# A change to a kernel

A Trainium2 kernel in raw Bass. Each change is traced through the code before it is run; then its result is given, and at the end why.

## The inputs

From the reference program:

~~~python
kernel_name = 'mk_gnn_resnorm_d2_gnn_r32_673f43'
_drawn_inputs = setup_inputs
def setup_inputs(seed: int=0):
    np.random.seed(seed)
    _w = jnp.asarray
    def _rec_inputs():
        import jax
        import jax.numpy as jnp
        _gk = jax.random.key(seed)
        x = 0.5001 + 0.2887 * jax.random.normal(jax.random.fold_in(_gk, 1), (3125, 128), jnp.float32)
        _s = jax.random.randint(jax.random.fold_in(_gk, 2), (50000,), 0, 3125, jnp.int32)
        _d = jax.random.randint(jax.random.fold_in(_gk, 3), (50000,), 0, 3125, jnp.int32)
        _loop = jnp.arange(3125, dtype=jnp.int32)
        src = jnp.concatenate([_s, _d, _loop])
        dst = jnp.concatenate([_d, _s, _loop])
        _o = jnp.argsort(dst, stable=True)
        src = src[_o]
        dst = dst[_o]
        edge_type_9 = jax.random.randint(jax.random.fold_in(_gk, 12), (103125,), 0, 9, jnp.int32)
        return (x, src, dst, edge_type_9)
    x, src, dst, edge_type_9 = _rec_inputs()
    def _L0_gnn_setup():
        import jax, jax.numpy as jnp
        import numpy as np
        N_NODES = 50000
        HIDDEN = 128
        N_REL = 9
        N_LAYERS = 3
        N_EDGES = 18750
        key = jax.random.key(seed)
        k1, k2, k3, k4, k5 = jax.random.split(key, 5)
        edge_index = jax.random.randint(k1, (2, N_EDGES), 0, N_NODES, dtype=jnp.int64 if jax.config.jax_enable_x64 else jnp.int32)
        edge_type = jax.random.randint(k2, (N_EDGES,), 0, N_REL, dtype=edge_index.dtype)
        embeddings = jax.random.uniform(k3, (N_NODES, HIDDEN), dtype=jnp.float32)
        weights = jax.random.uniform(k4, (N_LAYERS, N_REL, HIDDEN, HIDDEN), dtype=jnp.float32)
        biases = jax.random.uniform(k5, (N_LAYERS, N_REL, HIDDEN), dtype=jnp.float32)
        return {'edge_index': edge_index, 'edge_type': edge_type, 'embeddings': embeddings, 'weights': weights, 'biases': biases}
    _L0_gnn_all = _L0_gnn_setup()
    _L0_gnn_in = {k: v for k, v in _L0_gnn_all.items() if k in ('weights', 'biases')}
    del _L0_gnn_all
    def _L1_gnn_setup():
        import jax, jax.numpy as jnp
        import numpy as np
        N_NODES = 1250
        N_EDGES = 20000
        D_FEAT = 128
        key = jax.random.key(seed)
        k1, k2, k3, k4 = jax.random.split(key, 4)
        x = jax.random.normal(k1, (N_NODES, D_FEAT), dtype=jnp.float32)
        beta = jax.random.uniform(k2, (1,), dtype=jnp.float32)
        row = jax.random.randint(k3, (N_EDGES,), 0, N_NODES)
        col = (row + 1 + jax.random.randint(k4, (N_EDGES,), 0, N_NODES - 1)) % N_NODES
        edge_index = jnp.stack([row, col]).astype(jnp.int64)
        return {'x': x, 'beta': beta, 'edge_index': edge_index}
    _L1_gnn_all = _L1_gnn_setup()
    _L1_gnn_in = {k: v for k, v in _L1_gnn_all.items() if k in ('beta',)}
    del _L1_gnn_all
    return {'x': x, 'src': src, 'dst': dst, 'edge_type_9': edge_type_9, 'L0_gnn_weights': _L0_gnn_in['weights'], 'L0_gnn_biases': _L0_gnn_in['biases'], 'L1_gnn_beta': _L1_gnn_in['beta']}
def setup_inputs(seed=0):
    import zlib
    import numpy as np
    out = dict(_drawn_inputs(seed))
    spreads = {}
    factors = {}
    for name, (base, spread) in spreads.items():
        noise = np.random.default_rng([zlib.crc32(name.encode()), seed]).standard_normal(out[name].shape)
        drawn = base * np.exp(spread * noise) if base else spread * noise
        out[name] = jnp.asarray(drawn.astype(out[name].dtype))
    for name, factor in factors.items():
        out[name] = (out[name] * factor).astype(out[name].dtype)
    return out
~~~

## The kernel

This version passes the check below. Parts that the changes do not touch are left out, as marked.

~~~python
from contextlib import ExitStack
import concourse.bass as bass
from concourse import mybir
F32 = mybir.dt.float32
BF16 = mybir.dt.bfloat16
F16 = mybir.dt.float16
I32 = mybir.dt.int32
I16 = mybir.dt.int16
ALU = mybir.AluOpType
ACT = mybir.ActivationFunctionType
AX = mybir.AxisListType
P = 128
U = 8
HALF = 4
RB = 102
GR = 62
BODY = 24
PAIRS = 24
SLOTS = 4
BIG = 1.0e30
EPS = 1e-05
X0 = 6
KR = 28
KS = 14
ROW_BIT = 15
DIGIT = 11
def gnn_program(nc, x, src, dst, edge_type, weights, biases, beta, out):
    N, D = x.shape
    E = src.shape[0]
    L, R = weights.shape[0], weights.shape[1]
    NB = -(-N // P)
    NP = NB * P
    LAST = N - (NB - 1) * P
    RF = R * D
    ET = -(-E // (P * U)) * U
    FULL = E // ET
    REST = E - FULL * ET
    assert D == P and FULL == P - 1
    MB = -(-N // RB)
    NK = MB + 1
    PAD_ROW = MB * RB
    NT = -(-((E + MB * (P - 1)) // P) // BODY) * BODY
    TURNS = NT // BODY
    KW = NT + BODY
    GT = -(-E // P)
    LAP = MB - 1
    ROUNDS = GT // GR
    assert GT + LAP <= NT and ROUNDS * GR == GT and GR >= LAP + BODY and NT % PAIRS == 0 and PAIRS % SLOTS == 0
    SLOT_SHIFT = 16
    SLOT_MUL = -(-(1 << SLOT_SHIFT) // GR)
    assert GT * SLOT_MUL < 1 << 24 and all(t * SLOT_MUL >> SLOT_SHIFT == t // GR for t in range(GT))
    HN = -(-MB // SLOTS)
    TC = -(-NT // P)
    PW = P + 32
    SLO = [max(0, P * c - 32) for c in range(TC)]
    SHI = [min(GT, P * c + P) for c in range(TC)]
    assert LAP <= 32
    CP = 304
    EP = ET - CP
    HW = NT // 2
    ROW_SHIFT = 19
    ROW_MUL = -(-(1 << ROW_SHIFT) // RB)
    BLOCK_SHIFT = 10
    NINTH_SHIFT = 13
    NINTH_MUL = -(-(1 << NINTH_SHIFT) // R)
    JB = 5
    JOINT_MUL = -(-(1 << BLOCK_SHIFT) // JB)
    assert PAD_ROW * ROW_MUL < 1 << 24 and all(n * ROW_MUL >> ROW_SHIFT == n // RB for n in range(PAD_ROW + 1))
    assert all(n * NINTH_MUL >> NINTH_SHIFT == n // R for n in range(P % R * (R * NP // P) + P))
    assert all(b * JOINT_MUL >> BLOCK_SHIFT == b // JB for b in range(NB))
    assert CP <= REST and EP % KR == 0 and KR % KS == 0 and HW <= 512 and NT <= 1 << DIGIT
    assert BODY % PAIRS == 0 and BODY % U == 0 and U == 2 * SLOTS and ET <= KW and NT % SLOTS == 0
    assert R * NP < 1 << ROW_BIT and RB <= P and ROW_BIT + 7 <= 2 * DIGIT and NB % JB == 0 and PAD_ROW <= NP
    G3 = 3 * D
    XC = RF // G3
    XU = 5
    XB = 3
    XQ = NB * XC
    assert NB % XU == 0 and RF % G3 == 0
    XN = NB // XU
    BANKS = -(-NP // 512)
    assert BANKS == 7
    WIDTH = [min(512, NP - 512 * c) for c in range(BANKS)]
    CG = NB // JB
    CW = JB * RB
    assert CG <= 8 - XB and CW <= 512 and SLOTS * D <= 512
    CB = 10
    CR = 5
    CTURNS = -(-NT // CB)
    CQ = CTURNS * CB
    assert (L - 1) * TURNS < CTURNS < L * TURNS and CB % CR == 0 and CQ + CR < KW
    PARTS = [[] for _ in range(BODY)]
    for n in range(CG * CB):
        PARTS[n * BODY // (CG * CB)].append((n // CG, n % CG))
    BL = 3
    SC = BL * P
    CHUNKS = -(-NB // BL)
    SB = [min(BL, NB - BL * c) for c in range(CHUNKS)]
    SR = [min(P, MB * RB - P * (BL * c + n - 1)) for c, n in enumerate(SB)]
    SW = [P * (n - 1) + w for n, w in zip(SB, SR)]
    SK = CHUNKS * NB
    JL = 5
    SLICES = SK // JL
    VW = D + 1
    assert NB % JL == 0 and SC <= 512 and BL * VW <= 512 and SR[-1] >= LAST
    assert all(w == P for w in SR[:-1]) and SB[-1] == 1
    TO_TURN, TO_TOP, TO_SHIFT, LEAD = 2, 3, 5, NB + 7
    TO_PV, TO_OUT = LEAD + 2, LEAD + 4
    RING = 38
    assert RING >= TO_PV + 2
    table = nc.dram_tensor("scattered_edges", (P * NT, 1), I32, kind="Internal").ap()
    xt = nc.dram_tensor("x_of_type", (R * NP, D), F32, kind="Internal").ap()
    counts = nc.dram_tensor("edge_counts", (NB, P, NP), F32, kind="Internal").ap()
    absent = nc.dram_tensor("edge_absent", (NB, P, NP), BF16, kind="Internal").ap()
    with ExitStack() as ctx:
        def sb(name, shape, dt=F32):
            return ctx.enter_context(nc.sbuf_tensor(name, shape, dt))
        def sem(name):
            return ctx.enter_context(nc.semaphore(name))
# ... lines 120 to 128 left out
        iota_w = sb("iota_w", [P, RB])
        steps_down = sb("steps_down", [P, CG * P], F16)
        x0st = sb("x0st", [P, X0 - 2, 3 * D])
        arrays = sb("arrays", [P, 9, KW])
        gix, b7, tab = (arrays[:, n, :].bitcast(I32) for n in (0, 2, 3))
        rowf, wide, blk, key1, key2 = (arrays[:, n, :] for n in (1, 4, 5, 6, 7))
        blkt = arrays[:, 8, :].bitcast(I32)
        endcol = sb("endcol", [P, 1])
        ends = sb("ends", [P, MB], I32)
        betab = sb("betab", [P, 1])
        big = sb("big", [P, 1])
# ... lines 140 to 149 left out
        REGION = 26900
        region = sb("region", [P, REGION])
        used = [0]
        def part(words, dt=F32):
            a = region[:, used[0]:used[0] + words]
            used[0] += words
            assert used[0] <= REGION, used[0]
            return a if dt == F32 else a.bitcast(dt)
        eq = part(NK * ET // 2, BF16).rearrange("p (b t) -> p b t", b=NK)
        cum = part(NK * ET // 2, I16).rearrange("p (b t) -> p b t", b=NK)
        pay = part(CP * 2, I32).rearrange("p (t w) -> p t w", w=2)
        iota_s = part(NT // 2, F16)
        used[0] = MB * D
        cols = part(EP * 4)
        oh_q = part(KR * P, F16).rearrange("p (u d q) -> p u d q", u=KR, d=2)
        oh_s = part(KR * NT // 2, F16).rearrange("p (u s) -> p u s", u=KR)
        hot_q = part(KR * P // 2, F16).rearrange("p (u q) -> p u q", u=KR)
        pick = part(TC * PW).rearrange("p (c g) -> p c g", c=TC)
        wordt = part(TC * P)
        assert used[0] <= NK * ET
        keyb = blk[:, 0:ET // 2].bitcast(BF16)
        pos, posi, word = key1[:, 0:ET], blkt[:, 0:ET], key2[:, 0:ET].bitcast(I32)
        most = max(CP, EP)
        tmps = (blk[:, 0:most], wide[:, 0:most], rowf[:, 0:most], tab[:, 0:most].bitcast(F32))
        srci, dsti, typei = key1[:, 0:ET].bitcast(I32), key2[:, 0:ET].bitcast(I32), b7[:, 0:ET]
        used[0] = 0
        hn = part(MB * D)
        grow = part(GR * D)
        xst = part(XU * RF).rearrange("p (u w) -> p u w", u=XU)
        gpair = xst.rearrange("p u w -> p (u w)")[:, 0:NT].bitcast(I32)
        cl = part(CR * CG * P // 2, F16).rearrange("p (u w) -> p u w", u=CR)
        cr = part(CR * CW // 2, F16).rearrange("p (u w) -> p u w", u=CR)
        stage = part(NB * RB)
        mkst = part(NB * RB // 2, BF16)
        used[0] = 0
        unit = part(NP).rearrange("p (b d) -> p b d", b=NB)
        hA = part(NP)
        ring = part(RING * SC).rearrange("p (u w) -> p u w", u=RING)
        mk = part(3 * JL * SC // 2, BF16).rearrange("p (u j w) -> p u j w", u=3, j=JL)
        run = part(2 * SC).rearrange("p (u w) -> p u w", u=2)
        shift = part(2 * SC).rearrange("p (u w) -> p u w", u=2)
        spread = part(SC)
        ct = arrays[:, :, :].rearrange("p a w -> p (a w)")[:, 0:3 * JL * SC].rearrange("p (u j w) -> p u j w", u=3, j=JL)
        fin = wsb[:, :, :].rearrange("p r d -> p (r d)")[:, 0:NP].rearrange("p (b d) -> p b d", b=NB)
        ltri = oh[:, 0, :]
        shiftw = oh[:, 1, :]
        spots = x0st[:, :, :].rearrange("p u w -> p (u w)").bitcast(I32)
        slot_at, tile_due = spots[:, 0:NT], spots[:, NT:NT + NT // SLOTS]
        spare = oh[:, 2:8, :].rearrange("p u d -> p (u d)")
        x0 = [x0st[:, q, :] for q in range(X0 - 2)] + [spare[:, 0:G3], spare[:, G3:2 * G3]]
        iota_r = iota_w[:, 0:RB]
        ps = ctx.enter_context(nc.psum_tensor("ps", [P, 8, 512], F32))
        lane_r = ps[:, 5, 0:RB]
        lane_h = ps[:, 5, RB:RB + CG * P // 2].bitcast(F16)
        assert RB + CG * P // 2 <= 512
        s_edges = sem("s_edges")
        s_const = sem("s_const")
# ... lines 207 to 236 left out
        s_co = sem("s_co")
        s_ct = sem("s_ct")
        s_cz = sem("s_cz")
        s_cc = sem("s_cc")
        s_cm = sem("s_cm")
        s_cst = sem("s_cst")
        s_pl = sem("s_pl")
        s_un = sem("s_un")
# ... lines 245 to 263 left out
        block = ctx.enter_context(nc.Block())
        def values_of(eng, a, k, most, n, least=0):
            return nc.values_load_multi_w_load_instructions(
                a[0:1, bass.ds(k * n, n)], engines=[eng.engine], min_val=least, max_val=most)[1]
        def sums_at(k):
            return nc.values_load_multi_w_load_instructions(
                blkt[0:1, bass.ds(k * SLOTS, SLOTS)], engines=[mybir.EngineType.DVE], min_val=0, max_val=(MB - 1) * D,
                skip_runtime_bounds_check_because="blkt holds D times a group from 0 to MB - 1, made in this program")[1]
        def slots_at(k):
            return nc.values_load_multi_w_load_instructions(
                slot_at[0:1, bass.ds(k * PAIRS, PAIRS)], engines=[mybir.EngineType.PE], min_val=0, max_val=(GR - 1) * D,
                skip_runtime_bounds_check_because="slot_at holds D times a tile's number modulo GR, made in this program")[1]
        def reg_wait(eng, s, value):
            eng.wait_ge(s, value)
            eng.nop(nofuse=True)
        @block.vector
        def _(dve):
            steps = [0]
            def step(ins, mark=None):
                steps[0] += 1
                ins.then_inc(s_d, 1)
                dve.wait_ge(s_d, steps[0])
                if mark:
                    marks[mark] = steps[0]
# ... lines 288 to 343 left out
                def term(b):
                    nc_.scalar_tensor_tensor(out=tmps[b % 3][:, 0:n], in0=cum[:, b, lo:lo + n],
                                             scalar=off[:, b:b + 1], in1=eq[:, b, lo:lo + n],
                                             op0=ALU.add, op1=ALU.mult).then_inc(s_d, 1)
                    steps[0] += 1
# ... lines 349 to 390 left out
            def halves(n):
                return slice(n * HW, (n + 1) * HW)
            def plan(k):
# ... lines 394 to 423 left out
                else:
                    c = k - 13
                    w = min(P, NT - P * c)
                    nc_.tensor_scalar(pick[0:w, c, 0:SHI[c] - SLO[c]], iota_s[0:w, SLO[c]:SHI[c]], tilecol[0:w, c:c + 1],
                                      None, ALU.is_equal)
            MIDWAY = range(8, 8 + 2 * (13 + TC), 2)
            for t in range(EP):
                k = t % KR
                q, c = (cols[:, 4 * t + n:4 * t + n + 1] for n in range(2))
                if t >= KR and t % KS == 0:
                    dve.wait_ge(s_put, (t - KR) // KS + 1)
                nc_.tensor_scalar(hot_q[:, k, :], iota_s[:, 0:P], q, None, ALU.is_equal).then_inc(s_hot, 1)
                nc_.tensor_scalar(oh_s[:, k, :], iota_s, c, None, ALU.is_equal).then_inc(s_cell, 1)
                if t % 8 == 4 and t // 8 in MIDWAY:
                    plan(MIDWAY.index(t // 8))
            step(nc_.memset(hn[0:RB, :], 0.0))
# ... lines 440 to 449 left out
            def load_lanes(l):
                dve.wait_ge(s_ln, 1 + l)
            def one_hot(t):
                ins = nc_.tensor_scalar(oh[:, t % U, 0:RB], iota_r, rowf[:, t % NT:t % NT + 1], None, ALU.is_equal)
                if t % SLOTS == SLOTS - 1:
                    ins.then_inc(s_oh, 1)
            def cell_hots(q):
                nc_.tensor_scalar(cl[:, q % CR, :], lane_h, key1[:, q:q + 1], None, ALU.is_equal)
                nc_.tensor_scalar(cr[:, q % CR, :], lane_h[:, 0:CW], key2[:, q:q + 1], None, ALU.is_equal).then_inc(s_co, 1)
            dve.wait_ge(s_srt, 16)
            g, v, w = gpair[:, 0:NT], blk[:, 0:NT].bitcast(I32), tab[:, 0:NT]
# ... lines 461 to 471 left out
            step(nc_.tensor_scalar(g, g, (1 << ROW_BIT) - 1, None, ALU.bitwise_and))
            step(nc_.tensor_scalar(g, g, float(R * NP - 1), None, ALU.min))
            nc_.tensor_copy(rowf[:, NT:KW], rowf[:, 0:BODY])
            step(nc_.tensor_scalar(v, g, 7, None, ALU.arith_shift_right))
            step(nc_.tensor_scalar(w, g, P - 1, None, ALU.bitwise_and))
# ... lines 477 to 485 left out
            step(nc_.scalar_tensor_tensor(out=key2[:, 0:NT], in0=v, scalar=float(RB), in1=rowf[:, 0:NT],
                                          op0=ALU.mult, op1=ALU.add))
            step(nc_.tensor_scalar(wide[:, 0:NT], rowf[:, 0:NT], 0.0, 10000.0, ALU.min, ALU.mult))
            step(nc_.tensor_tensor(key2[:, 0:NT], key2[:, 0:NT], wide[:, 0:NT], ALU.add))
            step(nc_.tensor_scalar(wide[:, 0:NT], rowf[:, 0:NT], RB - 0.5, 10000.0, ALU.is_gt, ALU.mult))
            step(nc_.tensor_tensor(key2[:, 0:NT], key2[:, 0:NT], wide[:, 0:NT], ALU.add))
            nc_.memset(key2[:, NT:KW], -10000.0)
            nc_.memset(key1[:, NT:KW], 0.0)
            step(nc_.tensor_scalar(v, node, P - 1, None, ALU.bitwise_and))
            step(nc_.scalar_tensor_tensor(out=key1[:, 0:NT], in0=w, scalar=float(P), in1=v,
                                          op0=ALU.mult, op1=ALU.add))
            load_lanes(0)
            for q in range(CR - 1):
                cell_hots(q)
            def take_tiles(l, i, cells):
                first = NT * l
                for u in range(BODY):
                    n, t = divmod(u, SLOTS)
                    if t == 0:
                        bs = sums_at(i * (BODY // SLOTS) + n)
                        dve.wait_ge(s_used, (first + i * BODY + u) // SLOTS + 1)
                    one_hot(first + i * BODY + u + U)
                    for q, c in PARTS[u]:
                        if cells and c == 1:
                            dve.wait_ge(s_ct, i * CB + (CB * TURNS * l + q + 1))
                            cell_hots(i * CB + (CB * TURNS * l + q + CR - 1))
                    dve.wait_ge(s_add, i * BODY + (first + u + 2 * SLOTS))
                    h = hn[0:RB, bass.ds(bs[t], D)]
                    nc_.tensor_tensor(h, h, ps[0:RB, 6 + n % 2, t * D:(t + 1) * D], ALU.add).then_inc(s_add, 1)
            def take_turned(l, n, relu):
                lo, hi = SLOTS * n * RB, min(SLOTS * n + SLOTS, MB) * RB
                dve.wait_ge(s_tn, HN * (l - 1) + n + 1)
                if relu:
                    nc_.tensor_scalar(hB[:, lo:hi], ps[:, 5 + n % XB, 0:hi - lo], 0.0, None, ALU.max).then_inc(s_feat, 1)
                else:
                    nc_.tensor_copy(hB[:, lo:hi], ps[:, 5 + n % XB, 0:hi - lo]).then_inc(s_feat, 1)
            for l in range(L):
                if l:
                    for n in range(HN):
                        take_turned(l, n, True)
                    for q in range(XQ):
                        b, c, u = q // XC, q % XC, q // XC % XU
                        if c == 0 and XN * (l - 1) + b // XU:
                            dve.wait_ge(s_xd[u], 16 * (XN * (l - 1) + b // XU))
                        dve.wait_ge(s_xm, XQ * (l - 1) + q + 1)
                        nc_.tensor_tensor(xst[:, u, c * G3:(c + 1) * G3], ps[:, 5 + q % XB, 0:G3],
                                          bias[:, l * RF + c * G3:l * RF + (c + 1) * G3], ALU.add).then_inc(s_xe, 1)
                        if c == 1:
                            ins = nc_.memset(hn[0:RB, b * MB * D // NB:(b + 1) * MB * D // NB], 0.0)
                    step(ins)
                    load_lanes(l)
                full = min(TURNS, CTURNS - TURNS * l)
                for i in range(0, full):
                    take_tiles(l, i, True)
                if full < TURNS:
                    for i in range(full, TURNS):
                        take_tiles(l, i, False)
            for n in range(HN):
                take_turned(L, n, False)
            def moments(z, b):
                return nc_.bn_stats(stats[:, b, :], z[:, b, 0:D])
            def gather_moments():
                for b in range(NB):
                    ins = nc_.bn_aggr(mv[:, b, :], stats[:, b, :])
                step(ins)
            T0 = 3
            for b in range(0, NB, 4):
                n = min(4, NB - b)
                dve.wait_ge(s_t, T0 + b // 4 + 1)
                ins = nc_.tensor_tensor(nodes[:, b:b + n, 0:D], nodes[:, b:b + n, 0:D],
# ... lines 556 to 577 left out
            def keep_max(a):
                c, j = divmod(a, NB)
                w = SW[c]
                dve.wait_ge(s_ev, a + 1)
                best = run[:, c % 2, 0:w]
                if j == 0:
                    nc_.tensor_copy(best, ring[:, a % RING, 0:w]).then_inc(s_mx, 1)
                else:
                    dve.wait_ge(s_mx, a)
                    nc_.tensor_tensor(best, best, ring[:, a % RING, 0:w], ALU.max).then_inc(s_mx, 1)
            def find_top(c):
                n, w = SB[c], SR[c]
                wide_ = P if n > 1 else w
                dve.wait_ge(s_tr, c + 1)
                step(nc_.tensor_reduce(top[0:w, BL * c:BL * c + n],
                                       ps[0:w, 6, 0:n * P].rearrange("p (b m) -> p b m", b=n),
                                       AX.X, ALU.max, negate=True))
                nc_.tensor_tensor(spread[0:w, 0:n * wide_].rearrange("p (b m) -> p b m", b=n),
                                  ident[0:w, 0:wide_].unsqueeze(1).to_broadcast([w, n, wide_]),
                                  top[0:w, BL * c:BL * c + n].unsqueeze(2).to_broadcast([w, n, wide_]),
                                  ALU.mult).then_inc(s_dg, 1)
            def shifted(b):
                c, j = divmod(b, NB)
                if j == 0:
                    dve.wait_ge(s_sh, c + 1)
                s_ = ring[:, b % RING, 0:SW[c]]
                nc_.tensor_tensor(s_, s_, shift[:, c % 2, 0:SW[c]], ALU.add).then_inc(s_bs, 1)
            def weighted(b):
                c, j = divmod(b, NB)
                k = b // JL
                if b % JL == 0:
                    dve.wait_ge(s_cl[k % 3], 16 * (k // 3 + 1))
                dve.wait_ge(s_be, b + 1)
                e = ring[:, b % RING, 0:SW[c]]
                nc_.scalar_tensor_tensor(out=e, in0=e, scalar=1.0, in1=ct[:, k % 3, j % JL, 0:SW[c]],
                                         op0=ALU.min, op1=ALU.mult).then_inc(s_bw, 1)
            outs = [0]
            def sums_of(c):
                return ps[0:SR[c], 4 + c % 2, 0:SB[c] * VW].rearrange("p (t w) -> p t w", w=VW)
# ... lines 617 to 645 left out
            FULL_C = CHUNKS - 1
            for i in range(SK + LEAD + 1):
                if 1 <= i <= SK:
                    keep_max(i - 1)
                c = (i - NB - TO_TOP) // NB
                if (i - NB - TO_TOP) % NB == 0 and 0 <= c < CHUNKS:
                    find_top(c)
                if 0 <= i - LEAD < SK:
# ... lines 654 to 656 left out
                c, o = divmod(i - NB - TO_OUT, NB)
                if 0 <= c < FULL_C and o < (5 if c == FULL_C - 1 else 4):
                    finish(c, o)
            def normed(b, w=P):
                return nc_.tensor_scalar(fin[0:w, b, :], fin[0:w, b, :], mv[0:w, b, 0:1], mv[0:w, b, 1:2],
                                         ALU.subtract, ALU.mult)
            NF = BL * FULL_C
# ... lines 664 to 687 left out
        def _(sp):
# ... lines 689 to 709 left out
                sp.dma_start(xv[b * P:(b + 1) * P, 3 * c:3 * c + 3, :],
                             x0[q % X0].rearrange("p (r d) -> p r d", r=3)).then_inc(s_x0d[q % X0], 16)
            sp.wait_ge(s_d, marks["columns"])
            sp.wait_ge(s_scat, 16 * CP)
            sp.dma_start(tab[:, 0:NT], cells).then_inc(s_srt, 16)
            def pass_on(l):
                for t in range(GT):
                    sp.wait_ge(s_g[t % GR], 16 * (ROUNDS * l + t // GR + 1))
                    sp.sem_inc(s_seq, 1)
            pass_on(0)
            for l in range(1, L):
                for b in range(NB):
                    sp.wait_ge(s_xe, XB + XQ * (l - 1) + XC * (b + 1))
                    sp.dma_start(xv[b * P:(b + 1) * P, :, :],
                                 xst[:, b % XU, :].rearrange("p (r d) -> p r d", r=R)).then_inc(s_xd[b % XU], 16)
                pass_on(l)
            for u in range(XU):
                sp.wait_ge(s_xd[u], 16 * XN * (L - 1))
            sp.wait_ge(s_cst, 32 * CG * MB)
            def load_absent(k):
                if k >= 3:
                    sp.wait_ge(s_pa, JL * (k - 2))
                c, n = divmod(k, NB // JL)
                sp.dma_start(mk[:, k % 3, :, 0:SW[c]],
                             absent[JL * n:JL * n + JL, :, SC * c:SC * c + SW[c]].rearrange("j p m -> p j m"),
                             ).then_inc(s_mk[k % 3], 16)
            def load_counts(k):
                if k >= 3:
                    sp.wait_ge(s_bw, JL * (k - 2))
                c, n = divmod(k, NB // JL)
                sp.dma_start(ct[:, k % 3, :, 0:SW[c]],
                             counts[JL * n:JL * n + JL, :, SC * c:SC * c + SW[c]].rearrange("j p m -> p j m"),
                             ).then_inc(s_cl[k % 3], 16)
            for k in range(3):
                load_absent(k)
            sp.wait_ge(s_d, marks["added"])
            for k in range(3):
                load_counts(k)
            for k in range(3, 9):
                load_absent(k)
            for k in range(3, SLICES):
                if k + 6 < SLICES:
                    load_absent(k + 6)
                load_counts(k)
            for i in range(XN):
                sp.wait_ge(s_res, i + 1)
                lo, hi = i * XU, min((i + 1) * XU, NB - 1)
                sp.dma_start(out[lo * P:hi * P, :].rearrange("(b p) d -> p b d", p=P),
                             fin[:, lo:hi, :]).then_inc(s_out, 16)
# ... lines 759 to 761 left out
        def _(pool):
# ... lines 763 to 769 left out
            nc_.iota(iota_s, pattern=[[1, NT]], base=0, channel_multiplier=0,
                     allow_small_or_imprecise_dtypes=True).then_inc(s_pool, 1)
            nc_.iota(steps_down[:, :].rearrange("p (b m) -> p b m", m=P), pattern=[[P, CG], [0, P]], base=0, channel_multiplier=1,
                     allow_small_or_imprecise_dtypes=True).then_inc(s_pool, 1)
            nc_.iota(number[:, :], pattern=[[P, TC]], base=0, channel_multiplier=1,
# ... lines 775 to 792 left out
            for l in range(L):
# ... lines 794 to 799 left out
                for t in range(GT):
                    last = t + SLOTS - 1 - GR + LAP
                    if t % SLOTS == 0 and t + SLOTS - 1 >= GR:
                        pool.wait_ge(s_used, NT // SLOTS * l + last // SLOTS + 1)
                    pool.indirect_dma_start(
# ... lines 805 to 808 left out
        def _(pe):
            pe.wait_ge(s_pool, 13)
            pe.wait_ge(s_const, 112)
            def count_edges():
                pe.wait_ge(s_d, marks["counts"])
                pe.matmul(ps[:, 0, 0:NK], ltri, sm[:, 1, :], start=True, stop=True).then_inc(s_t, 1)
                pe.matmul(ps[:, 1, 0:NK], ones[:, :], sm[:, 1, :], start=True, stop=True).then_inc(s_t, 1)
            def turn_nodes(c):
                if c >= 2:
                    pe.wait_ge(s_x0c, c - 1)
                for b in range(4 * c, min(4 * c + 4, NB)):
                    mm = pe.transpose(ps[:, 2 + c % 2, (b % 4) * P:(b % 4 + 1) * P], nodes[:, b, 0:D], ident[:, :])
                mm.then_inc(s_x0t, 1)
            def first_x(b):
                pe.wait_ge(s_x0c, b // 4 + 1)
                for c in range(XC):
                    q = b * XC + c
                    if q >= 4:
                        pe.wait_ge(s_x0e, q - 3)
                    pe.matmul(ps[:, 4 + q % 4, 0:G3], ones[:, :], bias[:, c * G3:(c + 1) * G3],
                              start=True, stop=False)
                    pe.matmul(ps[:, 4 + q % 4, 0:G3], hB[:, b * P:(b + 1) * P],
                              wsb[:, 3 * c:3 * c + 3, :].rearrange("p r d -> p (r d)"),
                              start=False, stop=True).then_inc(s_x0m, 1)
            turn_nodes(0)
            for b in range(NB):
                if b % 4 == 0 and b // 4 + 1 < BANKS:
                    turn_nodes(b // 4 + 1)
                if b == 12:
# ... lines 838 to 842 left out
            for n in range(2):
                pe.matmul(ps[:, 5 + n, 0:HW], ones[0:MB - 1, :], past_t[0:MB - 1, n * HW:(n + 1) * HW],
                          start=True, stop=True)
            for n in range(2):
                pe.matmul(ps[:, 4 + 3 * n, 0:HW], shiftw[0:MB - 1, :], past_t[0:MB - 1, n * HW:(n + 1) * HW],
                          start=True, stop=True)
            for c in range(TC):
                w = min(P, NT - P * c)
                mm = pe.matmul(ps[0:w, 4, HW + c:HW + c + 1], past_t[0:MB - 1, P * c:P * c + w], shiftcol[0:MB - 1, 0:1],
                               start=True, stop=True)
            mm.then_inc(s_t, 1)
            def turn(source, ready=None):
                for b in range(NB):
                    if ready and b % 4 == 0:
                        ready(b // 4)
                    mm = pe.transpose(ps[:, b // 4, (b % 4) * P:(b % 4 + 1) * P], source(b), ident[:, :])
                    if b % 4 == 3 or b == NB - 1:
                        mm.then_inc(s_t, 1)
            pe.wait_ge(s_d, marks["totals"])
            for c in range(4):
                pe.matmul(ps[:, c, :], zerob[:, 0:P], zerob[:, :], start=True, stop=False,
                          skip_group_check=True)
            for t in range(EP):
# ... lines 866 to 868 left out
                for d in range(2):
                    for n in range(2):
                        mm = pe.matmul(ps[:, 2 * d + n, 0:HW], oh_q[:, k, d, :],
                                       oh_s[:, k, n * HW:(n + 1) * HW], start=False, stop=False,
                                       skip_group_check=True)
                if t % KS == KS - 1:
                    mm.then_inc(s_put, 1)
            for n in range(2):
                pe.matmul(ps[:, 4 + n, :], zerob[:, 0:P], zerob[:, :], start=True, stop=False, skip_group_check=True)
            pe.wait_ge(s_d, marks["words"])
            for c in range(TC):
                w = min(P, NT - P * c)
                mm = pe.transpose(ps[0:w, 6 + c // 4, c % 4 * P:(c % 4 + 1) * P], wide[:, P * c:P * c + w], ident[:, :])
                if c % 4 == 3 or c == TC - 1:
                    mm.then_inc(s_wt, 1)
            for c in range(TC):
                w = min(P, NT - P * c)
                if c % 4 == 0:
                    pe.wait_ge(s_wc, c // 4 + 1)
                for lo, hi in ((SLO[c], min(SHI[c], 512)), (max(SLO[c], 512), SHI[c])):
                    if lo < hi:
                        mm = pe.matmul(ps[:, 4 + lo // 512, lo % 512:lo % 512 + hi - lo], wordt[0:w, P * c:P * c + P],
                                       pick[0:w, c, lo - SLO[c]:hi - SLO[c]], start=False, stop=False,
                                       skip_group_check=True)
            mm.then_inc(s_pt, 1)
            pe.wait_ge(s_d, marks["rows"])
            for c in range(CG):
                pe.matmul(ps[:, c, 0:CW], zerob[:, 0:P], zerob[:, 0:CW], start=True, stop=False,
                          skip_group_check=True)
            pe.matmul(ps[:, 0, 0:RB], diag[:, P:2 * P], diag[:, P:P + RB], start=False, stop=False,
                      skip_group_check=True)
            def use_tiles(l, i, cells):
                first = NT * l
                for u in range(BODY):
                    n, t = divmod(u, SLOTS)
                    if u % PAIRS == 0:
                        at = slots_at((i * BODY + u) // PAIRS)
                        due = values_of(pe, tile_due, (i * BODY + u) // PAIRS, GT, PAIRS // SLOTS, 1)
                    if t == 0:
                        reg_wait(pe, s_seq, due[u % PAIRS // SLOTS] + GT * l)
                        pe.wait_ge(s_oh, i * (BODY // SLOTS) + (first // SLOTS + n + 1))
                        pe.wait_ge(s_add, i * BODY + (first + u + SLOTS))
                    mm = pe.matmul(ps[0:RB, 6 + n % 2, t * D:(t + 1) * D], oh[:, u % U, 0:RB], grow[:, bass.ds(at[u % PAIRS], D)],
                                   start=True, stop=True)
                    if t == SLOTS - 1:
                        mm.then_inc(s_used, 1)
                    for q, c in PARTS[u] if cells else ():
                        k = i * CB + (CB * TURNS * l + q)
                        if c == 0:
                            if q % CR == 0:
                                ready = values_of(pe, b7, k // CR, CG * (MB - 1) + 1, CR)
                            pe.wait_ge(s_co, k + 1)
                            reg_wait(pe, s_cz, ready[q % CR] + (CG - 1))
                        mm = pe.matmul(ps[:, c, 0:CW], cl[:, q % CR, c * P:(c + 1) * P], cr[:, q % CR, :],
                                       start=False, stop=False, skip_group_check=True)
                        if c == CG - 1:
                            mm.then_inc(s_ct, 1)
            def turn_steps():
                for b in range(CG):
                    mm = pe.transpose(ps[:, 5, RB + b * P // 2:RB + (b + 1) * P // 2].bitcast(BF16),
                                      steps_down[:, b * P:(b + 1) * P].bitcast(BF16), diag[:, P:2 * P])
                mm.then_inc(s_ln, 1)
            turn_steps()
            def turn_sums(l):
                pe.wait_ge(s_add, NT * l + 2 * SLOTS)
                for n in range(HN):
                    if n >= XB:
                        pe.wait_ge(s_feat, HN * (l - 1) + n - XB + 1)
                    for t in range(min(SLOTS, MB - SLOTS * n)):
                        b = SLOTS * n + t
                        mm = pe.transpose(ps[:, 5 + n % XB, t * RB:(t + 1) * RB], hn[0:RB, b * D:(b + 1) * D],
                                          ident[0:RB, 0:RB])
                    mm.then_inc(s_tn, 1)
                pe.wait_ge(s_feat, HN * l)
            for l in range(L):
                if l:
                    turn_sums(l)
                for q in range(XQ if l else 0):
                    b, c = q // XC, q % XC
                    pe.wait_ge(s_xe, XQ * (l - 1) + q + 1)
                    pe.matmul(ps[:, 5 + q % XB, 0:G3], hB[:, b * P:(b + 1) * P],
                              wsb[:, l * R + 3 * c:l * R + 3 * c + 3, :].rearrange("p r d -> p (r d)"),
                              start=True, stop=True).then_inc(s_xm, 1)
                if l:
                    pe.wait_ge(s_xe, XB + XQ * l)
                    turn_steps()
                full = min(TURNS, CTURNS - TURNS * l)
                for i in range(0, full):
                    use_tiles(l, i, True)
                if full < TURNS:
                    for i in range(full, TURNS):
                        use_tiles(l, i, False)
            pe.wait_ge(s_cz, CG + CG * MB)
            turn_sums(L)
            turn(lambda b: hB[:, b * P:(b + 1) * P])
            pe.wait_ge(s_d, marks["added"])
            turn(lambda b: unit[:, b, :], lambda c: pe.wait_ge(s_un, min(XN, (4 * c + 3) // XU + 1)))
            def scores(a):
                c, j = divmod(a, NB)
                k, w = a // JL, SW[c]
                if c == 0:
                    pe.wait_ge(s_bt, (P * j + P - 1) // 512 + 1)
                elif a == NB:
                    pe.wait_ge(s_bt, BANKS)
                if 1 <= a < 4:
                    pe.wait_ge(s_ut, a + 1)
                if a >= 4:
                    pe.wait_ge(s_ev, a - 3)
                pe.matmul(ps[:, a % 4, 0:w], hA[:, j * P:(j + 1) * P], hB[:, SC * c:SC * c + w], start=True, stop=False)
                if a % JL == 0:
                    pe.wait_ge(s_mk[k % 3], 16 * (k // 3 + 1))
                pe.matmul(ps[:, a % 4, 0:w], negi[:, :], mk[:, k % 3, j % JL, 0:w],
                          start=False, stop=True).then_inc(s_pa, 1)
            def turn_max(c):
                w = SR[c]
                pe.wait_ge(s_mx, NB * (c + 1))
                for t in range(SB[c]):
                    mm = pe.transpose(ps[0:w, 6, t * P:(t + 1) * P], run[:, c % 2, t * P:t * P + w], ident[:, :])
                mm.then_inc(s_tr, 1)
            def spread_max(c):
                pe.wait_ge(s_dg, c + 1)
                pe.matmul(ps[:, 7, 0:SW[c]], ones[0:SR[c], :], spread[0:SR[c], 0:SW[c]],
                          start=True, stop=True).then_inc(s_rp, 1)
            def weigh(b):
# ... lines 993 to 1000 left out
                for t in range(SB[c]):
                    mm = pe.matmul(ps[0:w, 4 + c % 2, t * VW:(t + 1) * VW], ring[:, b % RING, t * P:t * P + w],
                                   nodes[:, j, :], start=False, stop=(j == NB - 1), skip_group_check=True)
                mm.then_inc(s_bv, 1)
            for i in range(SK + TO_PV):
                if i < SK:
                    scores(i)
                c, o = divmod(i - NB, NB)
                if 0 <= c < CHUNKS and o == TO_TURN:
                    turn_max(c)
                if 0 <= c < CHUNKS and o == TO_SHIFT:
                    spread_max(c)
                if i >= TO_PV:
                    weigh(i - TO_PV)
        @block.scalar
        def _(act):
            def copy_turned(c):
                act.wait_ge(s_x0t, c + 1)
                n = min(4, NB - 4 * c)
                act.copy(hB[:, 4 * c * P:(4 * c + n) * P], ps[:, 2 + c % 2, 0:n * P]).then_inc(s_x0c, 1)
            copy_turned(0)
            for q in range(NB * XC):
                if q % (4 * XC) == 0 and q // (4 * XC) + 1 < BANKS:
                    copy_turned(q // (4 * XC) + 1)
                act.wait_ge(s_x0m, q + 1)
# ... lines 1026 to 1028 left out
            for t in range(EP):
                k = t % KR
                act.wait_ge(s_hot, t + 1)
                if t >= KR and t % KS == 0:
                    act.wait_ge(s_put, (t - KR) // KS + 1)
                for d in range(2):
# ... lines 1035 to 1037 left out
            for n in range(2):
                act.wait_ge(s_wt, n + 1)
                m = min(512, NT // P * P - 512 * n)
                ins = act.copy(wordt[:, 512 * n:512 * n + m], ps[:, 6 + n, 0:m])
                if 512 * n + m < NT and n:
                    ins = act.copy(wordt[0:NT % P, NT - NT % P:TC * P], ps[0:NT % P, 6 + n, m:m + P])
                ins.then_inc(s_wc, 1)
            act.wait_ge(s_d, marks["ends"])
            def refill(c, b):
                at = {b * RB // P: P + b * RB % P, b * RB // P + 1: b * RB % P}
                own = [j for j in range(c * JB, (c + 1) * JB) if j in at and (at[j] >= P or at[j] > P - RB)]
                runs = [(c * JB, (c + 1) * JB)]
                if own:
                    runs = [(lo, hi) for lo, hi in ((c * JB, own[0]), (own[-1] + 1, (c + 1) * JB)) if lo < hi]
                for lo, hi in runs:
                    ins = act.copy(ps[:, c, (lo - c * JB) * RB:(hi - c * JB) * RB], zerob[:, 0:(hi - lo) * RB])
                for j in own:
                    ins = act.copy(ps[:, c, (j - c * JB) * RB:(j - c * JB + 1) * RB], diag[:, at[j]:at[j] + RB])
                ins.then_inc(s_cz, 1)
            for b in range(MB):
                end = values_of(act, ends, b, CQ + 1, 1, 1)[0]
                reg_wait(act, s_ct, end)
                if b:
                    act.wait_ge(s_cst, 32 * CG * b)
                for c in range(CG):
                    act.copy(stage[:, CW * c:CW * (c + 1)], ps[:, c, 0:CW]).then_inc(s_cc, 1)
                    act.wait_ge(s_cc, CG * b + c + 1)
                    if b + 1 < MB:
                        refill(c, b + 1)
                    else:
                        act.sem_inc(s_cz, 1)
                act.activation(mkst, stage, ACT.Relu, bias=big[:, 0:1], scale=-BIG).then_inc(s_cm, 1)
                rows = slice(b * RB, (b + 1) * RB)
                act.wait_ge(s_cm, b + 1)
                for n, (a, t) in enumerate(((counts, stage), (absent, mkst))):
                    for c in range(CG):
                        if n or c:
                            act.wait_ge(s_cst, 16 * (2 * CG * b + CG * n + c))
                        act.dma_start(a[c * JB:(c + 1) * JB, :, rows].rearrange("j p m -> p j m"),
                                      t[:, CW * c:CW * (c + 1)].rearrange("p (j m) -> p j m", m=RB)).then_inc(s_cst, 16)
            act.wait_ge(s_d, marks["var0"])
            act.activation(sm[:, 9:11, 0:NB], sm[:, 9:11, 0:NB], ACT.Sqrt).then_inc(s_a, 1)
            act.wait_ge(s_d, marks["lengths"])
            for i in range(XN):
                act.wait_ge(s_pl, i + 1)
                for b in range(i * XU, (i + 1) * XU):
                    ins = act.activation(unit[:, b, :], nodes[:, b, 0:D], ACT.Copy, scale=sm[:, 10, b:b + 1])
                ins.then_inc(s_un, 1)
            for c in range(BANKS):
                act.wait_ge(s_t, 3 + 7 + c + 1)
                act.copy(hB[:, 512 * c:512 * c + WIDTH[c]], ps[:, c, 0:WIDTH[c]]).then_inc(s_ut, 1)
            for i in range(SK + LEAD):
                if i < SK:
                    c = i // NB
                    act.wait_ge(s_pa, i + 1)
                    if i >= RING:
                        act.wait_ge(s_bv, i - RING + 1)
                    act.copy(ring[:, i % RING, 0:SW[c]], ps[:, i % 4, 0:SW[c]]).then_inc(s_ev, 1)
                c, o = divmod(i - NB, NB)
                if 0 <= c < CHUNKS and o == TO_SHIFT:
                    act.wait_ge(s_rp, c + 1)
                    act.copy(shift[:, c % 2, 0:SW[c]], ps[:, 7, 0:SW[c]]).then_inc(s_sh, 1)
                if i >= LEAD:
                    b = i - LEAD
                    e = ring[:, b % RING, 0:SW[b // NB]]
                    act.wait_ge(s_bs, b + 1)
                    act.activation(e, e, ACT.Exp).then_inc(s_be, 1)
            NF = BL * (CHUNKS - 1)
# ... lines 1106 to 1109 left out
_INS = ['x', 'src', 'dst', 'edge_type_9', 'L0_gnn_weights', 'L0_gnn_biases', 'L1_gnn_beta']
def kernel(**inputs):
# ... lines 1112 to 1117 left out
    for name in _INS:
        a = _np.ascontiguousarray(inputs[name])
        arrays[f"in_{name}_dram"] = a
        args.append(nc.dram_tensor(f"in_{name}_dram", a.shape, _mybir.dt.from_np(a.dtype), kind="ExternalInput").ap())
    n, d = inputs['x'].shape
    args.append(nc.dram_tensor("out_0_dram", (n, d), _mybir.dt.float32, kind="ExternalOutput").ap())
# ... lines 1124 to 1127 left out
~~~

## The check

Each version is built for the chip and then run in the instruction-level simulator with its race detector on. The run must end, and the outputs must be finite and agree with the reference within bounds. A version can fail by a data race, a semaphore race, a deadlock, NaN or inf, wrong values, a read of memory that it has not written, or a refusal by the build. The simulator fills memory that was never written with NaN and refuses most reads of bytes that still belong to an earlier tile. The race detector takes semaphore waits and drains, with what follows from them, as order. Queue order serves between TensorE's matmuls and transposes, except in the row-tile case below; on another engine it does not order a compute instruction's write after an earlier compute instruction's read, whatever the distance. It also counts as data races, when nothing orders them, two engines on one PSUM bank and 32-partition quadrant, reads included; two matmuls from different row tiles of one tiling mode into one bank and quadrant; and two Pool instructions in which different Q7 cores both read or both write the same 16 partitions, the cores being counted from each operand's start partition. A wait on an engine's compute instruction covers its earlier compute instructions. Most reads of SBUF or PSUM bytes last written under another tensor's name are refused, padding included.

## Change 1, to the kernel above

~~~diff
--- before.py
+++ after.py
@@ -84,11 +84,12 @@
     CG = NB // JB
     CW = JB * RB
     assert CG <= 8 - XB and CW <= 512 and SLOTS * D <= 512
-    CB = 10
+    CB = 8
     CR = 5
+    CL = 8
     CTURNS = -(-NT // CB)
     CQ = CTURNS * CB
-    assert (L - 1) * TURNS < CTURNS < L * TURNS and CB % CR == 0 and CQ + CR < KW
+    assert (L - 1) * TURNS < CTURNS <= L * TURNS and CB % CL == 0 and CQ + CR < KW
     PARTS = [[] for _ in range(BODY)]
     for n in range(CG * CB):
         PARTS[n * BODY // (CG * CB)].append((n // CG, n % CG))
@@ -174,13 +175,13 @@
         srci, dsti, typei = key1[:, 0:ET].bitcast(I32), key2[:, 0:ET].bitcast(I32), b7[:, 0:ET]
         used[0] = 0
         hn = part(MB * D)
+        stage = part(NB * RB)
+        mkst = part(NB * RB // 2, BF16)
         grow = part(GR * D)
         xst = part(XU * RF).rearrange("p (u w) -> p u w", u=XU)
         gpair = xst.rearrange("p u w -> p (u w)")[:, 0:NT].bitcast(I32)
         cl = part(CR * CG * P // 2, F16).rearrange("p (u w) -> p u w", u=CR)
         cr = part(CR * CW // 2, F16).rearrange("p (u w) -> p u w", u=CR)
-        stage = part(NB * RB)
-        mkst = part(NB * RB // 2, BF16)
         used[0] = 0
         unit = part(NP).rearrange("p (b d) -> p b d", b=NB)
         hA = part(NP)
@@ -508,7 +509,8 @@
                     for q, c in PARTS[u]:
                         if cells and c == 1:
                             dve.wait_ge(s_ct, i * CB + (CB * TURNS * l + q + 1))
-                            cell_hots(i * CB + (CB * TURNS * l + q + CR - 1))
+                            if i * CB + (CB * TURNS * l + q + CR - 1) < CQ:
+                                cell_hots(i * CB + (CB * TURNS * l + q + CR - 1))
                     dve.wait_ge(s_add, i * BODY + (first + u + 2 * SLOTS))
                     h = hn[0:RB, bass.ds(bs[t], D)]
                     nc_.tensor_tensor(h, h, ps[0:RB, 6 + n % 2, t * D:(t + 1) * D], ALU.add).then_inc(s_add, 1)
@@ -725,11 +727,13 @@
                 pass_on(l)
             for u in range(XU):
                 sp.wait_ge(s_xd[u], 16 * XN * (L - 1))
-            sp.wait_ge(s_cst, 32 * CG * MB)
+            sp.wait_ge(s_ct, CQ + 1)
             def load_absent(k):
                 if k >= 3:
                     sp.wait_ge(s_pa, JL * (k - 2))
                 c, n = divmod(k, NB // JL)
+                if n == 0:
+                    sp.wait_ge(s_cst, 32 * CG * min(MB, -(-(SC * c + SW[c]) // RB)))
                 sp.dma_start(mk[:, k % 3, :, 0:SW[c]],
                              absent[JL * n:JL * n + JL, :, SC * c:SC * c + SW[c]].rearrange("j p m -> p j m"),
                              ).then_inc(s_mk[k % 3], 16)
@@ -915,11 +919,11 @@
                     for q, c in PARTS[u] if cells else ():
                         k = i * CB + (CB * TURNS * l + q)
                         if c == 0:
-                            if q % CR == 0:
-                                ready = values_of(pe, b7, k // CR, CG * (MB - 1) + 1, CR)
+                            if q % CL == 0:
+                                ready = values_of(pe, b7, k // CL, CG * (MB - 1) + 1, CL)
                             pe.wait_ge(s_co, k + 1)
-                            reg_wait(pe, s_cz, ready[q % CR] + (CG - 1))
-                        mm = pe.matmul(ps[:, c, 0:CW], cl[:, q % CR, c * P:(c + 1) * P], cr[:, q % CR, :],
+                            reg_wait(pe, s_cz, ready[q % CL] + (CG - 1))
+                        mm = pe.matmul(ps[:, c, 0:CW], cl[:, k % CR, c * P:(c + 1) * P], cr[:, k % CR, :],
                                        start=False, stop=False, skip_group_check=True)
                         if c == CG - 1:
                             mm.then_inc(s_ct, 1)
@@ -958,8 +962,8 @@
                 if full < TURNS:
                     for i in range(full, TURNS):
                         use_tiles(l, i, False)
+            turn_sums(L)
             pe.wait_ge(s_cz, CG + CG * MB)
-            turn_sums(L)
             turn(lambda b: hB[:, b * P:(b + 1) * P])
             pe.wait_ge(s_d, marks["added"])
             turn(lambda b: unit[:, b, :], lambda c: pe.wait_ge(s_un, min(XN, (4 * c + 3) // XU + 1)))
@@ -1078,6 +1082,7 @@
             act.wait_ge(s_d, marks["var0"])
             act.activation(sm[:, 9:11, 0:NB], sm[:, 9:11, 0:NB], ACT.Sqrt).then_inc(s_a, 1)
             act.wait_ge(s_d, marks["lengths"])
+            act.wait_ge(s_cst, 32 * CG * MB)
             for i in range(XN):
                 act.wait_ge(s_pl, i + 1)
                 for b in range(i * XU, (i + 1) * XU):
~~~

### Trace

1. Hunks, in order.
 - Constants: `CB` 10→8, new `CL = 8`, relaxed asserts. This changes `CTURNS`, `CQ` and `PARTS`.
 - Layout of `region`: `stage` and `mkst` move to just after `hn`; `grow`, `xst`, `gpair`, `cl`, `cr` shift up.
 - DVE `take_tiles`: `cell_hots` is guarded by `< CQ`.
 - SP: the `s_cst` total wait becomes `s_ct >= CQ + 1`, plus a per-chunk `s_cst` wait in `load_absent`.
 - PE `use_tiles`: loads 8 `ready` values instead of 5; slots are `k % CR`.
 - PE: `turn_sums(L)` goes before the `s_cz` wait.
 - ACT: new `s_cst` wait before `unit` is written.

2. Constants. N=3125, NB=25, MB=31, NT=840, TURNS=35, GT=806, CG=5, CW=510, KW=864. CTURNS = 840/8 = 105, CQ = 840, as before (84*10). The asserts read 70 < 105 <= 105, 8 % 8 = 0, 845 < 864. All hold. `full = min(35, 105 - 35l)` is 35 for l = 0, 1, 2, so cells fill every turn and the `full < TURNS` branches vanish.

3. `PARTS`. There are 40 entries at u = n*24//40, so (q,0) and (q,1) fall at u=3q, (q,2) and (q,3) at 3q+1, (q,4) at 3q+2. The last is n=39, u=23. Every entry is placed.

4. Do slots and `ready` indices agree? DVE writes slot q % 5 by absolute cell number. PE's old `q % CR` was local, valid only while CB % 5 = 0. With CB=8, turn 1 starts at k=8, slot 3, and the new `k % CR` gives 3. `ready` loads at q=0: k = 8i + 280l, a multiple of 8, and `ds(k//8*8, 8)` yields cells k..k+7. The last load covers 832..839 of b7. `ready[q % CL]` is then the cell's own value. PE holds 24+6+8 loaded values instead of 24+6+5; no register limit is printed, and 24 at once already build.

5. Deadlock in the new interleave? At u=3q of cell k DVE waits `s_ct >= k+1`, then writes cell k+4 into slot (k-1)%5. Even if no initial increment exists, that needs PE to reach u=3q+2. PE's group start there is at most 3q+2 and needs adds up to 3q-2, which DVE has done; the one-hots through 3q+5 were made by DVE at 3q-3. PE at cell k needs `s_co >= k+1`, made by DVE at u=3q-12. DVE's `s_used` wait at group g needs PE through 4g+3, whose cells need DVE no later than 4g-9. No cycle. ACT needs only earlier cells before it raises `s_cz`.

6. Last trip: l=2, i=34, q=3 is k=835 and writes cell 839. For k=836..839 the guard skips, so `s_co` ends at 840, exactly PE's last `k + 1`. No `cl`/`cr` write remains unobserved by PE.

7. Can `s_ct` reach 841? PE increments it 105*8 = 840 times. The printed lines show no extra increment, so this is a real suspicion. `ends` is loaded with bounds 1 to CQ+1, and DVE's wait k+1 for a slot freed by cell k-1 is tight only with one initial increment. The analogous `s_cz` has printed increments CG*MB, while PE's passing wait is CG+CG*MB, so this kernel does bias semaphores in omitted lines. `s_add` is biased by 8 and `s_xe` by XB likewise. The bias on `s_ct` is in omitted lines; the evidence favours 1.

8. New layout in words: hn 0-3968, stage 3968-6518, mkst 6518-7793, grow 7793-15729, xst 15729-21489, cl 21489-23089, cr 23089-24364. Late layout: unit 0-3200, hA 3200-6400, ring 6400-20992, mk 20992-23872, run 23872-24640, shift to 25408, spread to 25792. REGION 26900 holds, its peak being the unchanged first layout.

9. mk over xst's tail, cl and cr. SP waits every `s_xd` at its full count, so xst reads are done. `s_ct >= CQ+1` puts all cell matmuls before the DMA, and through `s_co` all `cell_hots`. This is why the guard of step 6 matters. mk no longer touches stage or mkst.

10. hA over stage's 3968-6400, whose DMA reads may now still be running. hA is filled from the turned `unit` (the filling lines are omitted, `s_bt`). PE turns `unit` only after `s_un`, and ACT raises `s_un` only after the new `s_cst` wait of 32*5*31 = 4960. The ring over mkst and stage's tail is written by ACT after that wait; ACT's own read of stage is closed by `s_cm`. Ring over grow and xst follows `s_pa`. run over cr follows `s_ev`, hence PE. Scratch use in omitted moment lines cannot be seen.

11. Early overlaps. cols is 3968-5984, oh_q to 9568, oh_s to 21328, hot_q to 23120, pick to 24240, wordt to 25136. cl/cr now cover hot_q, pick and the start of wordt. DVE's first `cell_hots` follows `load_lanes(0)`, a wait on `turn_steps`, which PE issues after the pick/wordt matmuls, and a wait covers earlier PE work. ACT's hot_q reads precede the oh_q matmuls. stage lies over cols and oh_q; ACT first writes it after block 0's cells, which follow those too. grow spans oh_q and oh_s as before, and is clear of gpair (15729-16569).

12. DRAM order for `absent`. Each block issues 10 serialized DMAs, 160 counts, equal to 32*CG. Chunk 0 needs columns 0-384: ceil(384/102)=4, wait 640. Chunk 7 ends at 3072, needing 31. Chunk 8 is 3072+90=3162, again 31. k rises monotonically and n=0 is each chunk's first k, so later slices are covered. `load_counts(k)` always follows `load_absent` for the same chunk, and 160 per block includes the counts half. No gap.

13. `turn_sums(L)` before `s_cz`. It writes banks 5, 6, 7; ACT's last reads are banks 0-4. Bank 5 also holds `lane_h`, which DVE reads in `cell_hots`; the last is before DVE's final add, and `turn_sums` waits `s_add >= 2520+8`. The turn of hB into banks 0-6 follows both `s_feat` and `s_cz >= 160`. Closed.

14. `ct` over arrays 0-6 (5760 words, part of key1): SP waits `marks["added"]`, after DVE's turned sums and so after PE's b7 loads and all cells.

15. Forecast. No printed line yields a fault. The riskiest new access is the mk DMA into cl/cr, closed by `sp.wait_ge(s_ct, CQ + 1)` with the guard; next is hA over stage, closed by ACT's `s_cst` wait. Remaining doubt is the unseen initial `s_ct` increment (a hang if missing) and omitted scratch writes. A pass is expected.

Verdict before the run: it passes the check (chance of passing: 80 in 100).

### Result

The version passed the check. It also gave the right result on a Trainium2 chip.

## Why change 1 passed

A near version failed with a data race:

~~~text
RaceCondition: Single-core race (core 0)
WRITE(region) without proper synchronization with prior op READ(region) which is Activation instruction #1781, but this WRITE is only synchronized with Activation instructions through #1780. The current op is SDMA packets on HWDGE queue of SP (qSPDynamicHW) engines 0,1,2,3,4,5,6,7,8,9,10,11,12,13,14,15 (#143 on engine 0).
Prior Instruction I-101040 : ACT Activation out=[dt.bfloat16@region_set+46178:[[53800, 128], [1, 2550]]] in=[dt.float32@region_set+20539:[[26900, 128], [1, 2550]], dt.float32@big_set:[[1, 128], [1, 1]], -1000000000000000000000000000000, 0] func=ActivationFunctionType.Relu  update:S[s_cm]++1
[cut]
~~~

From that version to this one:

~~~diff
--- before.py
+++ after.py
@@ -176,4 +176,6 @@
         used[0] = 0
         hn = part(MB * D)
+        stage = part(NB * RB)
+        mkst = part(NB * RB // 2, BF16)
         grow = part(GR * D)
         xst = part(XU * RF).rearrange("p (u w) -> p u w", u=XU)
@@ -181,6 +183,4 @@
         cl = part(CR * CG * P // 2, F16).rearrange("p (u w) -> p u w", u=CR)
         cr = part(CR * CW // 2, F16).rearrange("p (u w) -> p u w", u=CR)
-        stage = part(NB * RB)
-        mkst = part(NB * RB // 2, BF16)
         used[0] = 0
         unit = part(NP).rearrange("p (b d) -> p b d", b=NB)
@@ -510,5 +510,6 @@
                         if cells and c == 1:
                             dve.wait_ge(s_ct, i * CB + (CB * TURNS * l + q + 1))
-                            cell_hots(i * CB + (CB * TURNS * l + q + CR - 1))
+                            if i * CB + (CB * TURNS * l + q + CR - 1) < CQ:
+                                cell_hots(i * CB + (CB * TURNS * l + q + CR - 1))
                     dve.wait_ge(s_add, i * BODY + (first + u + 2 * SLOTS))
                     h = hn[0:RB, bass.ds(bs[t], D)]
@@ -727,4 +728,5 @@
             for u in range(XU):
                 sp.wait_ge(s_xd[u], 16 * XN * (L - 1))
+            sp.wait_ge(s_ct, CQ + 1)
             def load_absent(k):
                 if k >= 3:
@@ -1081,4 +1083,5 @@
             act.activation(sm[:, 9:11, 0:NB], sm[:, 9:11, 0:NB], ACT.Sqrt).then_inc(s_a, 1)
             act.wait_ge(s_d, marks["lengths"])
+            act.wait_ge(s_cst, 32 * CG * MB)
             for i in range(XN):
                 act.wait_ge(s_pl, i + 1)
~~~

The easiest place to break was the reuse of `region` once `load_absent` could start before ACT had finished exporting counts. Its first transfer's own `s_cst` wait is at 640, which is four of 31 blocks.

In the near version `cr` ended at word 20539, so `stage` was 20539-23089 and `mkst` 23089-24364. The message confirms this with the read at 20539 and the bf16 output at 46178, which is 2 * 23089. `mk` takes 20992-23872, so an SP transfer wrote over words of `region` that a Relu (`mkst, stage`) reads, with nothing that orders the write after that read. The transfer was ordered only through Activation #1780, not #1781. Of the printed SP transfers, only the `mk` loads write `region`.

Now `stage` and `mkst` lie at 3968-7793. `mk` instead covers the tail of `xst`, all of `cl` and part of `cr`. The `s_xd` waits and `sp.wait_ge(s_ct, CQ + 1)` close those, and the `< CQ` guard leaves no `cell_hots` write that no matmul consumes. `hA` and `ring` now cover the exported buffers. ACT's `s_cst` wait for 4960 precedes the writes of `unit`, and through `s_un` it also precedes the turn that feeds `hA`.

The deciding rule is the check's: only waits and what follows from them order a DMA write after another engine's read. No run shows the new layout without its added waits.

The trace in hindsight. The forecast was right. Steps 8 to 10 decided it: they recomputed both layouts, saw that `mk` no longer touches `stage` or `mkst`, and closed the new overlays with the `s_ct`, `s_xd` and `s_cst` waits. Step 12 supplied the `s_cst` wait at 640. Step 1 is false in one detail: it says that the new constants change `CQ`, while step 2 rightly finds 840 before and after; nothing rests on it. Step 7 rested on an inferred initial increment of `s_ct`. The run settles it: 105 * 8 = 840 increments come from PE, and SP's wait for 841 was met. Step 10's doubt about scratch use in left-out moment lines is settled for the simulator, which reported no race there.

To carry over. When a DMA prefetch into an overlaid buffer is started before an export has finished, compute the word ranges of both layouts and check that every reader and writer of the overlapped words is covered by a wait, including trailing writes that no consumer reads.
